# A change to a kernel

A Trainium2 kernel in raw Bass. Each change is traced through the code before it is run; then its result is given, and at the end why.

## The inputs

The reference program's inputs, by name, type and shape:

~~~text
L0_attn_x: float32 [4, 1024, 128]
L0_attn_Wq: float32 [128, 512]
L0_attn_Wkv: float32 [128, 1024]
L0_attn_Wout: float32 [512, 128]
L0_attn_lambda_q1: float32 [32]
L0_attn_lambda_k1: float32 [32]
L0_attn_lambda_q2: float32 [32]
L0_attn_lambda_k2: float32 [32]
L0_attn_gamma: float32 [64]
L0_ffn_sim_matrix: float32 [128, 16]
L0_ffn_gates: float32 [16]
L0_ffn_q_proj: float32 [16, 128, 64]
L0_ffn_k_proj: float32 [16, 128, 64]
L0_ffn_v_proj: float32 [16, 128, 64]
L0_ffn_o_proj: float32 [16, 64, 128]
~~~

## The kernel

This version passes the check below. Parts that the changes do not touch are left out, as marked.

~~~python
import math
from contextlib import ExitStack
import numpy as np
import concourse.bass as bass
from concourse import mybir
F32 = mybir.dt.float32
F16 = mybir.dt.float16
BF16 = mybir.dt.bfloat16
U32 = mybir.dt.uint32
ALU = mybir.AluOpType
ACT = mybir.ActivationFunctionType
AX = mybir.AxisListType
P = 128
B, T, C = 4, 1024, 128
NT = T // P
# ... lines 16 to 18 left out
STEPS = B * G
# ... lines 20 to 22 left out
HALF = T // 2
# ... lines 24 to 26 left out
LN_EPS = 1e-5
# ... lines 28 to 46 left out
E, DE = 16, 64
MASKED = -1e30
GATE_LEAST = 1e-12
# ... lines 50 to 55 stand in the diff
LAST_UNIT = STEPS * UNITS - 1
HALVES = 2 * STEPS
RSQ_SHIFT = 2.0 ** 30
RSQ_LEAST = 2.0 ** -64
# ... lines 60 to 67 left out
    half, rest = divmod(s - lag, 8)
# ... lines 69 to 87 left out
def block_kernel(nc, x, wq, wkv, wout, lq1, lk1, lq2, lk2, gamma, sim, gates, eq, ek, ev, eo, out):
    ctx = ExitStack()
    with ctx:
        stack_of = {"memory": ctx}
        def sb(name, shape, dt=F32):
            return stack_of["memory"].enter_context(nc.sbuf_tensor(name, shape, dt))
# ... lines 94 to 110 left out
        iota = sb("iota", [P, E])
# ... lines 112 to 120 left out
        gs = sb("gs", [P, 8, B * NT])
# ... lines 122 to 148 left out
        trans_ps = ps("trans_ps", [P, 2, 512])
        attn_ps = ps("attn_ps", [P, HALF])
        misc_ps = ps("misc_ps", [P, 512])
# ... lines 152 to 157 left out
        ew_split = sb("ew_split", [P, 2, E, 3 * DE], F16)
        eow_split = sb("eow_split", [P, 2, E // 2, C], F16)
        rw_all = sb("rw_all", [P, B * NT, E])
# ... lines 161 to 170 stand in the diff
        sb("up_to_prob_T", [P, (59 * 1024 - 56 * 1024 - 256) // 4 - 6])
        xs = sb("xs", [P, 2, E, C])
        gl = sb("gl", [P, 8, B * NT, E])
        xsT = sb("xsT", [P, X_BUFS, 2, E, P], F16)
        p2 = prob2[:, 2:4, :]
        p2T = sb("p2T", [P, NT, P])
        mx = prob2[:, 0:2, :].rearrange("p r (e d) -> p r e d", d=DE)
        mxT = sb("mxT", [P, 2, E // 2, P], F16)
        yo = prob1[:, 4, 0:2 * C].rearrange("p (r c) -> p r c", r=2)
        t_ps = ps("t_ps", [P, 2, 512])
        s2_ps = ps("s2_ps", [P, T])
        qkv_ps = ps("qkv_ps", [P, 512])
        qk_ps = ps("qk_ps", [P, 1024], F16)
        o2_ps = ps("o2_ps", [P, 512])
        y_ps = ps("y_ps", [P, 512])
        x_in, const_in = [sem(f"x_in{b}") for b in range(B)], sem("const_in")
# ... lines 187 to 201 left out
        cols_ok, attn_nT_ok, out_ok, resid_ok = (sem(n) for n in ("cols_ok", "attn_nT_ok", "out_ok", "resid_ok"))
# ... lines 203 to 205 left out
        g_top, w_scaled, w_hi, w_lo = sem("g_top"), sem("w_scaled"), sem("w_hi"), sem("w_lo")
        c2_v, c2_a, c2_p = sem("c2_v"), sem("c2_a"), sem("c2_p")
        g_sum, g_mean, g_c, g_sq, g_var, g_y, g_scale, g_nrm, g_n, g_T, g_A, g_V, g_lg, g_v, g_pool, g_seen, g_sub, g_root, g_ein, g_exp, g_kept, g_rec, rw_ok = (
            sem("g_" + n) for n in ("sum", "mean", "centred", "sq", "var", "y", "scale", "norm_in", "normed",
                                    "T", "A", "V", "lg", "v", "pool", "seen", "logit", "root", "exp_in", "exp", "kept", "rec", "rw"))
# ... lines 211 to 231 stand in the diff
        def misc_free(eng, s, it, first, last):
            kind, which = misc_fill_before(s, first, last)
# ... lines 234 to 241 left out
            else:
                eng.wait_ge(resid_ok, 4 * it + which + 1)
# ... lines 244 to 344 left out
        def _(pool):
# ... lines 346 to 414 left out
            def weights_low(n):
                e0, e1 = W_PARTS[n]
                pool.wait_ge(w_hi, n + 1)
                pool.tensor_tensor(ew_split[:, 1, e0:e1, :], ew[:, e0:e1, :], ew_split[:, 0, e0:e1, :], ALU.subtract).then_inc(w_lo, 1)
# ... lines 419 to 425 stand in the diff
                                   rw_all[:, bass.ds(m, 1), :].rearrange("p a e -> p e a").to_broadcast([P, E, C]),
                                   ALU.mult).then_inc(xs_ok, 1)
            pool_links = {}
            def link(ins, sm=g_pool):
                pool_links[sm.name] = pool_links.get(sm.name, 0) + 1
                ins.then_inc(sm, 1)
                pool.wait_ge(sm, pool_links[sm.name])
            def rows(x, b):
                return x[:, b * NT:(b + 1) * NT]
            def per_token(ap):
                return ap.unsqueeze(2).to_broadcast([P, NT, E])
            def polished(b, k_out, done):
                y, v, t = (rows(gs[:, k, :], b) for k in (4, 2, 5))
                link(pool.tensor_tensor(t, v, y, ALU.mult))
                link(pool.tensor_tensor(t, t, y, ALU.mult))
                link(pool.tensor_scalar(t, t, -0.5, 1.5, ALU.mult, ALU.add))
                link(pool.tensor_tensor(rows(gs[:, k_out, :], b), t, y, ALU.mult), done)
            def ln2_centre(b):
                pool.wait_ge(g_sq, NT * (b + 1))
                pool.wait_ge(g_mean, b + 1)
                pool.tensor_scalar(rows(gs[:, 2, :], b), rows(gs[:, 7, :], b), 1.0 / C, LN_EPS, ALU.mult, ALU.add).then_inc(g_var, 1)
                pool.tensor_tensor(rows(x2n, b), rows(resid, b), rows(gs[:, 1, :], b).unsqueeze(2).to_broadcast([P, NT, C]),
                                   ALU.add).then_inc(g_c, 1)
            def ln2_scale(b):
                pool.wait_ge(g_var, b + 1)
                pool.wait_ge(g_y, 4 * b + 2)
                polished(b, 0, g_scale)
                t, scale = rows(gs[:, 5, :], b), rows(gs[:, 0, :], b)
# ... lines 454 to 460 stand in the diff
                pool.wait_ge(g_y, 4 * b + 4)
                polished(b, 3, g_pool)
                out3 = rows(gs[:, 3, :], b)
                pool.tensor_scalar(out3, out3, RSQ_SHIFT ** 0.5, 1.0 / GATE_LEAST, ALU.mult, ALU.min).then_inc(g_root, 1)
            def gate_logit(b):
                pool.wait_ge(g_seen, b + 1)
                pool.tensor_tensor(rows(gl[:, 0, :, :], b), rows(gl[:, 1, :, :], b),
                                   sgate[:, :].unsqueeze(1).to_broadcast([P, NT, E]), ALU.subtract).then_inc(g_sub, 1)
            def gate_chosen(b):
                lg = rows(gl[:, 0, :, :], b)
                best = rows(top8, b)[:, :, 0:1].rearrange("p t a -> p (t a)")
                two, idx = rows(top2f, b), rows(top8i, b)
                one, zero = rows(gs[:, 1, :], b), rows(gs[:, 0, :], b)
                pool.wait_ge(g_top, tops(b) + 2 * NT)
                link(pool.tensor_scalar(one, best, 0.0, 1.0, ALU.max, ALU.mult))
                link(pool.tensor_scalar(rows(gl[:, 2, :, :], b), lg, 0.0, 1.0, ALU.max, ALU.mult))
                pool.tensor_tensor(rows(gl[:, 7, :, :], b), rows(gl[:, 2, :, :], b), per_token(one), ALU.subtract).then_inc(g_ein, 1)
                link(pool.tensor_scalar(zero, best, 0.0, float(E), ALU.is_gt, ALU.mult))
                link(pool.tensor_copy(two, idx[:, :, 0:2]))
# ... lines 480 to 486 stand in the diff
                    link(pool.tensor_scalar(same, same, 0.0, 1.0, ALU.is_equal, ALU.mult))
                link(pool.tensor_tensor(rows(gl[:, 4, :, :], b), rows(gl[:, 2, :, :], b), rows(gl[:, 3, :, :], b), ALU.add))
# ... lines 489 to 548 stand in the diff
                    gate_chosen(3)
                elif m == 20:
                    gate_kept(3)
# ... lines 552 to 554 left out
        def _(pe):
# ... lines 556 to 558 left out
            pe.matmul(misc_ps[:, 0:E], ones[:, :], small[:, 0, :], start=True, stop=True).then_inc(c2_p, 1)
# ... lines 560 to 684 left out
            def project(h):
                pe.wait_ge(attn_nT_ok, h + 1)
                for t in range(4):
                    mm = pe.matmul(misc_ps[:, t * P:(t + 1) * P], attn_nT[:, t, :], wo_sb[:, G - 1, :], start=True, stop=True)
# ... lines 689 to 695 stand in the diff
                        mm = pe.transpose(gate_ps(b, half)[:, t * P:(t + 1) * P], x2n[:, b * NT + half * 4 + t, :], ident[:, :])
                    mm.then_inc(g_T, 1)
            def gate_logits(b):
# ... lines 699 to 704 stand in the diff
                                       simn_split[:, w_part, :], start=k == 0, stop=k == 2)
                mm.then_inc(g_lg, 1)
            for bank in range(2):
                pe.wait_ge(probT_ok[bank], 8 * HALVES)
            pe.wait_ge(attnT_ok, HALVES - 1)
# ... lines 710 to 712 left out
            pe.wait_ge(resid_ok, HALVES - 2)
            transposed_rows(attnT, misc_ps)
            last_values(1)
            last_values(2)
# ... lines 717 to 745 stand in the diff
                    gate_logits(3)
            def tiles2(it, first, last):
                for t in range(NT + PART2_LAG if last else NT):
# ... lines 749 to 788 left out
                    def m_transposes(bank):
# ... lines 790 to 795 left out
                        for g in range(4):
                            e = 8 * bank + 2 * g
                            mm = pe.transpose(t_ps[:, bank, g * P:(g + 1) * P],
                                              mx[:, v % 2, e:e + 2, :].rearrange("p e d -> p (e d)"), ident[:, :])
                        mm.then_inc(mT_ps, 1)
                    if live(4):
# ... lines 802 to 807 stand in the diff
                            for n, (x_part, w_part) in enumerate(SPLIT_PRODUCTS):
                                mm = pe.matmul(y_ps[:, 0:C], mxT[:, x_part, g, :], eow_split[:, w_part, g, :],
                                               start=g == 0 and n == 0, stop=g == 7 and n == 2)
                        mm.then_inc(y_ok, 1)
                    if live(1):
# ... lines 813 to 819 left out
                        mm.then_inc(qkt_ps, 1)
                    experts(0)
                    p_transposes(0)
                    p_transposes(1)
# ... lines 824 to 831 stand in the diff
                        for k0 in range(0, keys, 512):
                            k1 = min(k0 + 512, keys)
# ... lines 834 to 841 left out
                    if live(2):
# ... lines 843 to 845 left out
                        pe.wait_ge(kv_read, m - 1)
                        pe.wait_ge(kv_first_ok, it + 1 if t >= 2 else it)
# ... lines 848 to 854 stand in the diff
                    experts(2)
                    experts(3)
# ... lines 857 to 862 left out
        def _(act):
# ... lines 864 to 906 left out
            def neg_mean(b):
                act.wait_ge(g_sum, b + 1)
                act.activation(gs[:, 1, b * NT:(b + 1) * NT], gs[:, 0, b * NT:(b + 1) * NT], ACT.Copy, scale=-1.0 / C).then_inc(g_mean, 1)
            def ln2_squares(m0, m1):
                act.wait_ge(g_mean, m0 // NT + 1)
                for m in range(m0, m1):
                    act.activation(x2n[:, m, :], resid[:, m, :], ACT.Square, bias=gs[:, 1, m:m + 1],
                                   accum_out=gs[:, 7, m:m + 1]).then_inc(g_sq, 1)
            def seed(b, ready, k):
                cols = slice(b * NT, (b + 1) * NT)
                rsqrt_seed(gs[:, 4, cols], gs[:, 3, cols], gs[:, 2, cols], ready, b + 1, g_y, 4 * b + k)
# ... lines 918 to 920 left out
            def weights_high(n):
                e0, e1 = W_PARTS[n]
                act.wait_ge(w_scaled, n // 2 + 1)
                act.activation(ew_split[:, 0, e0:e1, :], ew[:, e0:e1, :], ACT.Copy).then_inc(w_hi, 1)
# ... lines 925 to 928 left out
            def slots(it, first, last):
                end = LAST_SLOTS if last else SLOTS
                for s in range(end):
# ... lines 932 to 979 left out
                    if half is not None:
# ... lines 981 to 983 left out
                        act.activation(attnT[:, :], attn_ps[:, :], ACT.Copy).then_inc(attnT_ok, 1)
# ... lines 985 to 994 left out
            def gate_high(b, halves=(0, 1)):
                if b >= 2:
                    act.wait_ge(g_lg, b - 1)
                for half in halves:
# ... lines 999 to 1006 stand in the diff
                act.wait_ge(norm_P, h)
                act.activation(attn[:, :, :, :].rearrange("p t h d -> p (t h d)"), src, ACT.Copy).then_inc(attn_copied, 1)
                act.activation(attn_sq[:, :, :, :].rearrange("p t h d -> p (t h d)"), src, ACT.Square,
                               scale=DV ** -0.5).then_inc(attn_copied, 1)
            def root_seed(h):
                act.wait_ge(root_P, 5 * h)
                act.activation(tl[:, 5, :], sums[:, h % 4, 0, :], ACT.Copy, scale=RMS_EPS).then_inc(root_A, 1)
                act.wait_ge(stat_ok, h + 1)
                act.activation(tl[:, 1, :], tl[:, 0, :], ACT.Ln, bias=rms_least[:, :], scale=RMS_SHIFT).then_inc(root_A, 1)
                act.wait_ge(root_A, 3 * h + 2)
                act.activation(tl[:, 2, :], tl[:, 1, :], ACT.Exp, scale=-0.5).then_inc(root_A, 1)
            def columns_copy(h):
                act.wait_ge(cols_ok, h + 1)
                act.wait_ge(out_ok, h)
                act.activation(attn_nT[:, :, :].rearrange("p t q -> p (t q)"), misc_ps[:, :], ACT.Copy).then_inc(attn_nT_ok, 1)
            def x_high(m, r):
# ... lines 1023 to 1077 stand in the diff
                    gate_high(3, (m - 9,))
                elif m == 15:
                    gate_exp(3)
            def tiles2(it, first, last):
                for t in range(NT + PART2_LAG if last else NT):
# ... lines 1083 to 1088 left out
                    if live(1):
                        v = (t - 1) % NT
                        act.wait_ge(qkt_ps, m)
                        if not (first and t == 1):
                            act.wait_ge(s2_ok, m - 1)
                        act.activation(qkT[:, :, v * P:(v + 1) * P], qk_ps[:, 0:3 * P].rearrange("p (n q) -> p n q", n=3),
                                       ACT.Copy).then_inc(qkt_ok, 1)
                    if live(2):
# ... lines 1097 to 1101 left out
                        act.activation(p2T[:, 0:blocks, :], t_ps[:, 0, 0:blocks * P].rearrange("p (k q) -> p k q", k=blocks),
                                       ACT.Copy).then_inc(pT_A, 1)
# ... lines 1104 to 1112 left out
                    if live(3):
                        for bank in range(2):
# ... lines 1115 to 1117 left out
                            act.activation(mxT[:, 0, 4 * bank:4 * bank + 4, :],
                                           t_ps[:, bank, :].rearrange("p (g q) -> p g q", g=4), ACT.Copy).then_inc(mT_hi, 1)
                    if live(0):
                        if t == 1:
# ... lines 1122 to 1128 stand in the diff
                        act.activation(qs[:, t % 2, 0, 0:DE], qkv_ps[:, 0:DE], ACT.Copy, scale=DE ** -0.5 / WSCALE).then_inc(hi2, 1)
                        act.activation(qs[:, t % 2, 1, :].rearrange("p (n d) -> p n d", n=2),
                                       qkv_ps[:, DE:2 * DE].unsqueeze(1).to_broadcast([P, 2, DE]), ACT.Copy,
# ... lines 1132 to 1138 stand in the diff
            for it in range(1, B - 1):
                tiles2(it, False, False)
            tiles2(B - 1, False, True)
        @block.vector
        def _(dve):
            def newton(y, v, t, u, sm, base):
# ... lines 1145 to 1148 left out
                dve.tensor_scalar(u, u, -0.5, 1.5, ALU.mult, ALU.add).then_inc(sm, 1)
# ... lines 1150 to 1155 left out
            def link(ins, sm):
                links[sm.name] = links.get(sm.name, 0) + 1
                ins.then_inc(sm, 1)
                dve.wait_ge(sm, links[sm.name])
            def polished(y, v, t, u, sm, done=None):
                link(dve.tensor_tensor(t, v, y, ALU.mult), sm)
                link(dve.tensor_tensor(t, t, y, ALU.mult), sm)
                link(dve.tensor_scalar(t, t, -0.5, 1.5, ALU.mult, ALU.add), sm)
                link(dve.tensor_tensor(u, t, y, ALU.mult), done or sm)
# ... lines 1165 to 1202 left out
            def proj_low(part, j, src):
                kind, half = part[0], int(part[1])
                dve.wait_ge(high_ok[kind], 2 * j + half + 1)
                cols = slice(half * HALF, (half + 1) * HALF)
# ... lines 1207 to 1217 left out
            dve.tensor_reduce(lam[:, 0:2], lam_pr[:, :, :], AX.X, ALU.add).then_inc(lam_chain, 1)
# ... lines 1219 to 1224 left out
            for b in range(1, B):
                dve.wait_ge(ln_sq, b + 1)
                dve.tensor_reduce(stat[:, 0, b * NT:(b + 1) * NT], tiles(xsq[b]), AX.X, ALU.add).then_inc(ln_v, 1)
            dve.wait_ge(ln_v, 13)
            dve.tensor_scalar(stat[:, 2, NT:], stat[:, 0, NT:], 1.0 / C, LN_EPS, ALU.mult, ALU.add).then_inc(ln_v, 1)
# ... lines 1230 to 1232 left out
            def rows(x, b):
                return x[:, b * NT:(b + 1) * NT, :]
            def per_tile(k, b):
                return gs[:, k, b * NT:(b + 1) * NT]
# ... lines 1237 to 1261 stand in the diff
                r = LAST_UNIT % PROBS
                dve.tensor_tensor(prob1[:, r, :], prob1[:, r, :], prob2[:, LAST_UNIT % 4, :], ALU.add).then_inc(mix_ok, 1)
            def last_stat(h):
                dve.wait_ge(attn_copied, 2 * (h + 1))
                dve.wait_ge(root_P, 5 * h)
                dve.tensor_reduce(tl[:, 0, :].rearrange("p (h t) -> p h t", h=2),
                                  attn_sq[:, :, :, :].rearrange("p t h d -> p h t d"), AX.X, ALU.add).then_inc(stat_ok, 1)
            def last_root(h):
                dve.wait_ge(root_P, 5 * (h + 1))
                dve.wait_ge(norm_P, h)
                dve.reciprocal(tl[:, 6, :], tl[:, 4, :]).then_inc(root_V, 1)
            def last_add(h):
# ... lines 1274 to 1276 left out
                dve.tensor_tensor(rows4, rows4, misc_ps[:, :].rearrange("p (t c) -> p t c", t=4), ALU.add).then_inc(resid_ok, 1)
# ... lines 1278 to 1329 left out
            def gate_low(b, halves=(0, 1)):
                for half in halves:
                    dve.wait_ge(g_A, 2 * b + half + 1)
                    cols = slice(half * HALF, (half + 1) * HALF)
                    dve.tensor_tensor(x2T[:, b % 2, 1, cols], gate_ps(b, half), x2T[:, b % 2, 0, cols],
                                      ALU.subtract).then_inc(g_V, 1)
            def per_token(ap):
                return ap.unsqueeze(2).to_broadcast([P, NT, E])
            def per_expert(ap):
                return ap.unsqueeze(1).to_broadcast([P, NT, E])
            def gate_read(b):
                dve.wait_ge(g_root, b + 1)
                dve.wait_ge(g_lg, b + 1)
# ... lines 1343 to 1349 stand in the diff
                for t in range(b * NT, (b + 1) * NT):
                    dve.max(out=top8[:, t, :], in_=gl[:, 0, t, :]).then_inc(g_top, 1)
# ... lines 1352 to 1422 stand in the diff
                    gate_read(3)
                elif m == 14:
                    gate_top(3)
                elif m == 17:
                    gate_sums(3)
            def tiles2(it, first, last):
                for t in range(NT + PART2_LAG if last else NT):
# ... lines 1430 to 1442 left out
                    if live(2):
                        v = (t - 2) % NT
                        if v >= 4:
# ... lines 1446 to 1448 left out
                            dve.tensor_copy(p2T[:, 4:v + 1, :],
                                            t_ps[:, 1, 0:(v - 3) * P].rearrange("p (k q) -> p k q", k=v - 3)).then_inc(pT_V, 1)
                        else:
                            dve.sem_inc(pT_V, 1)
                    if live(1):
                        v = (t - 1) % NT
                        dve.wait_ge(s2_ok, m)
                        dve.tensor_reduce(nm2[:, v % 2:v % 2 + 1], s2_ps[:, 0:(v + 1) * P], AX.X, ALU.max, negate=True).then_inc(max2, 1)
                    if live(2):
                        v = (t - 2) % NT
                        dve.wait_ge(exp2, m - 1)
                        dve.reciprocal(rec2[:, v % 2:v % 2 + 1], sum2[:, v % 2:v % 2 + 1]).then_inc(rec2_ok, 1)
                        dve.wait_ge(pv2, m - 1)
# ... lines 1462 to 1468 stand in the diff
                    if live(3):
                        for bank in range(2):
# ... lines 1471 to 1474 left out
                    if live(0):
                        dve.wait_ge(hi2, 2 * (m + 1))
                        dve.wait_ge(kv_read, m + 1)
                        dve.scalar_tensor_tensor(out=qs[:, t % 2, 0, DE:2 * DE], in0=qkv_ps[:, 0:DE], scalar=DE ** -0.5 / WSCALE,
                                                 in1=qs[:, t % 2, 0, 0:DE], op0=ALU.mult, op1=ALU.subtract).then_inc(lo2, 1)
                        dve.scalar_tensor_tensor(out=qs[:, t % 2, 2, :].rearrange("p (n d) -> p n d", n=2),
# ... lines 1481 to 1488 stand in the diff
            tiles2(B - 1, False, True)
_INS = ["L0_attn_x", "L0_attn_Wq", "L0_attn_Wkv", "L0_attn_Wout", "L0_attn_lambda_q1", "L0_attn_lambda_k1",
# ... lines 1491 to 1505 left out
~~~

## The check

Each version is built for the chip and then run in the instruction-level simulator with its race detector on. The run must end, and the outputs must be finite and agree with the reference within bounds. A version can fail by a data race, a semaphore race, a deadlock, NaN or inf, wrong values, a read of memory that it has not written, or a refusal by the build. The simulator fills memory that was never written with NaN and refuses most reads of bytes that still belong to an earlier tile.

## Change 1, to the kernel above

~~~diff
--- before.py
+++ after.py
@@ -50,6 +50,7 @@
 WSCALE = 64.0
 PART2_LAG = 4
 X_AHEAD = 2
+TOGETHER = 3
 X_BUFS = 4
 SQUARES_FIRST = 5
 LAST_SLOTS = SLOTS + TRANS_LAG
@@ -161,10 +162,10 @@
         top8 = sb("top8", [P, B * NT, 8])
         top8i = sb("top8i", [P, B * NT, 8], U32)
         top2f = sb("top2f", [P, B * NT, 2])
-        kv2 = sb("kv2", [P, NT, 2 * DE])
+        v2 = sb("v2", [P, NT, DE])
         qkT = sb("qkT", [P, 3, T], F16)
         qs = sb("qs", [P, 2, 3, P], F16)
-        kv_first = sb("kv_first", [P, 2 * DE])
+        v_first = sb("v_first", [P, DE])
         nm2 = sb("nm2", [P, 2])
         sum2 = sb("sum2", [P, 2])
         rec2 = sb("rec2", [P, 2])
@@ -211,21 +212,19 @@
         xT_in = [sem(f"p2_xT_in{n}") for n in range(X_BUFS)]
         (xs_ok, xs_hi, xs_lo, qkv_ok, hi2, lo2, kv_read, kv_first_ok, qkt_ps, qkt_ok, s2_ok, max2, exp2, pT_ps,
          pT_A, pT_V, pv2, rec2_ok, mx_ok, mT_ps, mT_hi, mT_lo, y_ok, y_done) = (sem("p2_" + n) for n in (
-            "xs", "xs_hi", "xs_lo", "qkv", "hi", "lo", "kv_read", "kv_first", "qkt_ps", "qkt", "s", "max", "exp",
+            "xs", "xs_hi", "xs_lo", "qkv", "hi", "lo", "kv_read", "v_first", "qkt_ps", "qkt", "s", "max", "exp",
             "pT_ps", "pT_A", "pT_V", "pv", "rec", "mx", "mT_ps", "mT_hi", "mT_lo", "y", "y_done"))
         stored = [sem("stored0"), sem("stored1")]
         C2V = 12
         def gate_ps(b, half):
-            if b < 2:
-                return t_ps[:, half, :]
-            if b == 2:
-                return (y_ps[:, :], s2_ps[:, 512:1024])[half]
-            return s2_ps[:, 512:1024]
+            if b == 1:
+                return s2_ps[:, half * 512:(half + 1) * 512]
+            return t_ps[:, half, :] if b < TOGETHER else s2_ps[:, 512:1024]
         def logits_ps(b):
-            return (qkv_ps[:, :] if b == 0 else s2_ps[:, 512:1024])[:, 0:NT * E]
-        NORMED = (NT, NT + 1, NT + 2, NT + 3)
+            return qkv_ps[:, b * NT * E:(b + 1) * NT * E] if b < TOGETHER else s2_ps[:, 512:512 + NT * E]
+        NORMED = (NT, 2 * NT, 3 * NT, 3 * NT + 1)
         def tops(b):
-            return b * 2 * NT + 3 * (b > 0)
+            return b * 2 * NT + 3 * (b == TOGETHER)
         W_PARTS = ((0, 4), (4, 8), (8, 12), (12, 16))
         def act_scaled(units):
             return sum(n % 8 in ACT_SCALES or n == LAST_UNIT for n in range(units))
@@ -419,7 +418,7 @@
             def scale_by_experts(m):
                 if m % NT == 0:
                     pool.wait_ge(g_n, NORMED[m // NT])
-                    pool.wait_ge(rw_ok, m // NT + 1)
+                    pool.wait_ge(rw_ok, 1 + (m // NT) // TOGETHER)
                 if m >= 2:
                     pool.wait_ge(xs_lo, m - 1)
                 pool.tensor_tensor(xs[:, m % 2, :, :], x2n[:, bass.ds(m, 1), :].to_broadcast([P, E, C]),
@@ -454,7 +453,7 @@
                 link(pool.tensor_tensor(t, scale, scale, ALU.mult))
                 link(pool.tensor_tensor(t, t, rows(gs[:, 7, :], b), ALU.mult))
                 pool.tensor_scalar(rows(gs[:, 2, :], b), t, RSQ_SHIFT, RSQ_LEAST, ALU.mult, ALU.max).then_inc(g_nrm, 1)
-                pool.wait_ge(g_c, b)
+                pool.wait_ge(g_c, b - TOGETHER + 1)
                 pool.tensor_tensor(rows(x2n, b), rows(x2n, b), scale.unsqueeze(2).to_broadcast([P, NT, C]), ALU.mult).then_inc(g_n, 1)
             def norm_root(b):
                 pool.wait_ge(g_nrm, b + 1)
@@ -480,7 +479,7 @@
                 link(pool.tensor_tensor(two, two, zero.unsqueeze(2).to_broadcast([P, NT, 2]), ALU.add))
                 for n in range(2):
                     if n == 0:
-                        pool.wait_ge(g_ein, b + 1)
+                        pool.wait_ge(g_ein, 2)
                     same = rows(gl[:, 2 + n, :, :], b)
                     link(pool.tensor_tensor(same, iota[:, :].unsqueeze(1).to_broadcast([P, NT, E]),
                                             two[:, :, n:n + 1].to_broadcast([P, NT, E]), ALU.subtract))
@@ -489,60 +488,35 @@
                 link(pool.tensor_scalar(rows(gl[:, 2, :, :], b), lg, 0.0, 1.0, ALU.is_gt, ALU.mult))
                 link(pool.tensor_tensor(rows(gl[:, 5, :, :], b), rows(gl[:, 2, :, :], b), rows(gl[:, 4, :, :], b), ALU.add))
             def gate_kept(b):
-                pool.wait_ge(g_exp, b + 1)
+                pool.wait_ge(g_exp, 2)
                 pool.tensor_tensor(rows(gl[:, 1, :, :], b), rows(gl[:, 6, :, :], b), rows(gl[:, 5, :, :], b), ALU.mult).then_inc(g_kept, 1)
             def gate_weights(b):
-                pool.wait_ge(g_rec, b)
+                pool.wait_ge(g_rec, 1)
                 pool.tensor_tensor(rows(rw_all, b), rows(gl[:, 1, :, :], b), per_token(rows(gs[:, 1, :], b)), ALU.mult).then_inc(rw_ok, 1)
-            pool.wait_ge(g_n, NT)
-            weights_low(0)
-            pool.wait_ge(g_sub, 1)
-            weights_low(1)
             root(HALVES - 2)
             norm(HALVES - 2)
+            for n in range(TOGETHER):
+                pool.wait_ge(g_sub, n + 1)
+                weights_low(n)
             scale_by_experts(0)
-            weights_low(2)
-            ln2_centre(1)
-            pool.wait_ge(g_scale, 1)
-            pool_links[g_scale.name] = 1
-            ln2_scale(1)
             weights_low(3)
             root(HALVES - 1)
             scale_by_experts(1)
-            norm_root(1)
             pool.wait_ge(cols_ok, HALVES - 1)
             norm(HALVES - 1)
             scale_by_experts(2)
             pool.wait_ge(w_hi, 5)
             pool.tensor_tensor(eow_split[:, 1, :, :], eow[:, :, :], eow_split[:, 0, :, :], ALU.subtract).then_inc(w_lo, 1)
+            pool.wait_ge(g_scale, TOGETHER)
+            pool_links[g_scale.name] = TOGETHER
             for m in range(3, B * NT):
                 scale_by_experts(m)
-                if m == 3:
-                    gate_logit(1)
-                elif m == 4:
-                    gate_chosen(1)
-                    ln2_centre(2)
-                elif m == 5:
-                    ln2_scale(2)
-                elif m == 6:
-                    gate_kept(1)
-                elif m == 7:
-                    norm_root(2)
-                    gate_weights(1)
-                elif m == 8:
-                    gate_logit(2)
-                elif m == 9:
+                if m == 10:
                     ln2_centre(3)
-                elif m == 10:
-                    gate_chosen(2)
-                elif m == 11:
+                elif m == 12:
                     ln2_scale(3)
-                elif m == 12:
-                    gate_kept(2)
                 elif m == 13:
                     norm_root(3)
-                elif m == 14:
-                    gate_weights(2)
                 elif m == 16:
                     gate_logit(3)
                 elif m == 18:
@@ -689,7 +663,9 @@
                 mm.then_inc(out_ok, 1)
             def gate_transposes(b, halves=(0, 1)):
                 pe.wait_ge(g_n, NORMED[b])
-                if b:
+                if b == 2:
+                    pe.wait_ge(g_V, 2)
+                if b == TOGETHER:
                     pe.wait_ge(g_V, 2 * b + halves[0])
                 for half in halves:
                     for t in range(4):
@@ -699,6 +675,8 @@
                 pe.wait_ge(g_V, 2 * (b + 1))
                 if b == 0:
                     pe.wait_ge(c2_v, C2V)
+                else:
+                    pe.wait_ge(g_seen, b)
                 for t in range(NT):
                     for k, (x_part, w_part) in enumerate(SPLIT_PRODUCTS):
                         mm = pe.matmul(logits_ps(b)[:, t * E:(t + 1) * E], x2T[:, b % 2, x_part, t * P:(t + 1) * P],
@@ -717,29 +695,25 @@
             gate_logits(0)
             for kt in range(3, 6):
                 last_values(kt)
+            gate_transposes(1)
             pe.wait_ge(attn_copied, 2 * (HALVES - 1))
             columns(HALVES - 2)
             last_values(6)
             last_values(7)
+            gate_logits(1)
             project(HALVES - 2)
+            gate_transposes(2)
             pe.wait_ge(attnT_ok, HALVES)
             transposed_rows(attnT_last, trans_ps[:, 1, :])
+            gate_logits(2)
             pe.wait_ge(mask_ok, 6)
-            pe.wait_ge(g_seen, 1)
+            pe.wait_ge(g_seen, TOGETHER)
             def between(m, group):
-                if m == 0 and group == 1:
+                if m == 0 and group == 3:
                     pe.wait_ge(resid_ok, HALVES - 1)
                     columns(HALVES - 1)
-                    gate_transposes(1)
-                elif m == 0 and group == 3:
+                elif m == 1 and group == 3:
                     project(HALVES - 1)
-                    gate_logits(1)
-                elif m == 2 and group == 3:
-                    pe.wait_ge(resid_ok, HALVES)
-                    pe.wait_ge(g_seen, 2)
-                    gate_transposes(2)
-                elif m == 3 and group == 3:
-                    gate_logits(2)
                 elif m in (9, 10) and group == 3:
                     gate_transposes(3, (m - 9,))
                 elif m == 11 and group == 3:
@@ -802,6 +776,7 @@
                         pe.wait_ge(mT_lo, 2 * (m - 3))
                         if m == 4:
                             pe.wait_ge(w_lo, 5)
+                            pe.wait_ge(resid_ok, HALVES)
                         else:
                             pe.wait_ge(y_done, m - 4)
                         for g in range(8):
@@ -824,8 +799,8 @@
                     if live(1):
                         v = (t - 1) % NT
                         pe.wait_ge(qkt_ok, m)
-                        if m in (5, 13):
-                            pe.wait_ge(g_seen, 3 if m == 5 else 4)
+                        if m == 13:
+                            pe.wait_ge(g_seen, B)
                         if not (first and t == 1):
                             pe.wait_ge(exp2, m - 1)
                         keys = (v + 1) * P
@@ -848,7 +823,7 @@
                         if not (first and t == 2):
                             pe.wait_ge(mx_ok, m - 2)
                         for kb in range(v + 1):
-                            mm = pe.matmul(o2_ps[:, 0:2 * DE], p2T[:, kb, :], kv2[:, kb, :], start=kb == 0, stop=kb == v)
+                            mm = pe.matmul(o2_ps[:, 0:DE], p2T[:, kb, :], v2[:, kb, :], start=kb == 0, stop=kb == v)
                         mm.then_inc(pv2, 1)
                     m_transposes(0)
                     m_transposes(1)
@@ -999,8 +974,8 @@
                     act.wait_ge(g_T, 2 * b + half + 1)
                     act.activation(x2T[:, b % 2, 0, half * HALF:(half + 1) * HALF], gate_ps(b, half), ACT.Copy).then_inc(g_A, 1)
             def gate_exp(b):
-                cols = slice(b * NT, (b + 1) * NT)
-                act.wait_ge(g_ein, b + 1)
+                cols = slice(b * NT, max(b + 1, TOGETHER) * NT)
+                act.wait_ge(g_ein, 1 + b // TOGETHER)
                 act.activation(gl[:, 6, cols, :], gl[:, 7, cols, :], ACT.Exp).then_inc(g_exp, 1)
             def rows_copies(h, src):
                 act.wait_ge(rows_ok, h + 1)
@@ -1023,55 +998,51 @@
                 act.wait_ge(xs_ok, m + 1)
                 act.activation(xs_split[:, r, 0, :, :], xs[:, r, :, :], ACT.Copy).then_inc(xs_hi, 1)
             seed(0, g_var, 0)
+            neg_mean(1)
+            ln2_squares(NT, NT + 4)
+            gate_high(0)
+            seed(0, g_nrm, 2)
+            ln2_squares(NT + 4, 2 * NT)
+            rows_copies(HALVES - 2, misc_ps[:, :])
+            seed(1, g_var, 0)
+            root_seed(HALVES - 2)
+            neg_mean(2)
+            ln2_squares(2 * NT, 2 * NT + 4)
+            gate_high(1)
+            seed(1, g_nrm, 2)
+            ln2_squares(2 * NT + 4, 3 * NT)
+            columns_copy(HALVES - 2)
+            seed(2, g_var, 0)
             act.wait_ge(experts_in, 16 * 5)
             weights_scaled(0)
             weights_high(0)
-            gate_high(0)
-            seed(0, g_nrm, 2)
-            rows_copies(HALVES - 2, misc_ps[:, :])
-            weights_high(1)
-            root_seed(HALVES - 2)
-            neg_mean(1)
-            ln2_squares(NT, NT + 4)
-            columns_copy(HALVES - 2)
-            gate_exp(0)
+            gate_high(2)
+            seed(2, g_nrm, 2)
             act.wait_ge(pv_ok, 8 * HALVES)
             act.wait_ge(mix_ok, STEPS * UNITS)
             act.activation(attnT_last, attn_ps[:, :], ACT.Copy).then_inc(attnT_ok, 1)
-            ln2_squares(NT + 4, 2 * NT)
+            weights_high(1)
             weights_scaled(1)
+            rows_copies(HALVES - 1, trans_ps[:, 1, :])
             weights_high(2)
-            rows_copies(HALVES - 1, trans_ps[:, 1, :])
+            gate_exp(0)
+            weights_high(3)
             x_high(0, 0)
-            weights_high(3)
-            seed(1, g_var, 0)
             root_seed(HALVES - 1)
-            seed(1, g_nrm, 2)
             act.activation(eow[:, :, :], eow[:, :, :], ACT.Copy, scale=WSCALE).then_inc(w_scaled, 1)
             x_high(1, 1)
             act.wait_ge(w_scaled, 3)
             act.activation(eow_split[:, 0, :, :], eow[:, :, :], ACT.Copy).then_inc(w_hi, 1)
-            columns_copy(HALVES - 1)
-            gate_high(1)
             def extra(m):
                 if m == 0:
-                    neg_mean(2)
-                    ln2_squares(2 * NT, 3 * NT)
-                elif m == 1:
-                    gate_exp(1)
-                    seed(2, g_var, 0)
-                elif m == 2:
-                    seed(2, g_nrm, 2)
-                    gate_high(2)
-                elif m == 3:
+                    columns_copy(HALVES - 1)
+                elif m == 4:
                     neg_mean(3)
                     ln2_squares(3 * NT, 3 * NT + 4)
-                elif m == 4:
+                elif m == 5:
                     ln2_squares(3 * NT + 4, 4 * NT)
-                elif m == 6:
+                elif m == 7:
                     seed(3, g_var, 0)
-                elif m == 7:
-                    gate_exp(2)
                 elif m == 8:
                     seed(3, g_nrm, 2)
                 elif m in (9, 10):
@@ -1122,7 +1093,7 @@
                             if not first:
                                 act.wait_ge(pv2, m - 1)
                             act.wait_ge(kv_read, m)
-                            act.activation(kv2[:, 0, :], kv_first[:, :], ACT.Copy).then_inc(kv_first_ok, 1)
+                            act.activation(v2[:, 0, :], v_first[:, :], ACT.Copy).then_inc(kv_first_ok, 1)
                         act.wait_ge(qkv_ok, m + 1)
                         if not (first and t < 2):
                             act.wait_ge(qkt_ps, m - 1)
@@ -1132,7 +1103,7 @@
                                        scale=1.0 / WSCALE).then_inc(hi2, 1)
                         if t == 0 and not first:
                             act.wait_ge(kv_first_ok, it)
-                        act.activation(kv_first[:, :] if t == 0 else kv2[:, t, :], qkv_ps[:, DE:3 * DE],
+                        act.activation(v_first[:, :] if t == 0 else v2[:, t, :], qkv_ps[:, 2 * DE:3 * DE],
                                        ACT.Copy, scale=1.0 / WSCALE).then_inc(kv_read, 1)
                         extra(m)
             tiles2(0, True, False)
@@ -1237,25 +1208,25 @@
             def ln2_sum(b):
                 dve.wait_ge(resid_ok, 2 * G * (b + 1))
                 dve.tensor_reduce(per_tile(0, b), rows(resid, b), AX.X, ALU.add).then_inc(g_sum, 1)
-            def ln2_variance():
-                dve.wait_ge(g_sq, NT)
-                dve.tensor_scalar(per_tile(2, 0), per_tile(7, 0), 1.0 / C, LN_EPS, ALU.mult, ALU.add).then_inc(g_var, 1)
-            def ln2_root():
-                dve.wait_ge(g_var, 1)
-                dve.wait_ge(g_y, 2)
-                polished(per_tile(4, 0), per_tile(2, 0), per_tile(5, 0), per_tile(0, 0), g_v, g_scale)
-            def ln2_normed():
-                for m in range(NT):
+            def ln2_variance(b):
+                dve.wait_ge(g_sq, NT * (b + 1))
+                dve.tensor_scalar(per_tile(2, b), per_tile(7, b), 1.0 / C, LN_EPS, ALU.mult, ALU.add).then_inc(g_var, 1)
+            def ln2_root(b):
+                dve.wait_ge(g_var, b + 1)
+                dve.wait_ge(g_y, 4 * b + 2)
+                polished(per_tile(4, b), per_tile(2, b), per_tile(5, b), per_tile(0, b), g_v, g_scale)
+            def ln2_normed(b):
+                for m in range(b * NT, (b + 1) * NT):
                     dve.tensor_scalar(x2n[:, m, :], resid[:, m, :], gs[:, 1, m:m + 1], gs[:, 0, m:m + 1],
                                       ALU.add, ALU.mult).then_inc(g_n, 1)
-            def norm_squares():
-                link(dve.tensor_tensor(per_tile(5, 0), per_tile(0, 0), per_tile(0, 0), ALU.mult), g_v)
-                link(dve.tensor_tensor(per_tile(5, 0), per_tile(5, 0), per_tile(7, 0), ALU.mult), g_v)
-                link(dve.tensor_scalar(per_tile(2, 0), per_tile(5, 0), RSQ_SHIFT, RSQ_LEAST, ALU.mult, ALU.max), g_nrm)
-            def norm_root():
-                dve.wait_ge(g_y, 4)
-                polished(per_tile(4, 0), per_tile(2, 0), per_tile(5, 0), per_tile(3, 0), g_v)
-                link(dve.tensor_scalar(per_tile(3, 0), per_tile(3, 0), RSQ_SHIFT ** 0.5, 1.0 / GATE_LEAST, ALU.mult, ALU.min), g_root)
+            def norm_squares(b):
+                link(dve.tensor_tensor(per_tile(5, b), per_tile(0, b), per_tile(0, b), ALU.mult), g_v)
+                link(dve.tensor_tensor(per_tile(5, b), per_tile(5, b), per_tile(7, b), ALU.mult), g_v)
+                link(dve.tensor_scalar(per_tile(2, b), per_tile(5, b), RSQ_SHIFT, RSQ_LEAST, ALU.mult, ALU.max), g_nrm)
+            def norm_root(b):
+                dve.wait_ge(g_y, 4 * b + 4)
+                polished(per_tile(4, b), per_tile(2, b), per_tile(5, b), per_tile(3, b), g_v)
+                link(dve.tensor_scalar(per_tile(3, b), per_tile(3, b), RSQ_SHIFT ** 0.5, 1.0 / GATE_LEAST, ALU.mult, ALU.min), g_root)
             def last_mix():
                 dve.wait_ge(scaled_A, act_scaled(LAST_UNIT + 1))
                 dve.wait_ge(mix_ok, LAST_UNIT)
@@ -1343,7 +1314,7 @@
                 link(dve.tensor_tensor(rows(gl[:, 1, :, :], b), logits_ps(b).rearrange("p (t e) -> p t e", t=NT),
                                        per_token(per_tile(3, b)), ALU.mult), g_seen)
             def gate_top(b):
-                if b == 0:
+                if b < TOGETHER:
                     dve.tensor_tensor(rows(gl[:, 0, :, :], b), rows(gl[:, 1, :, :], b), per_expert(sgate[:, :]),
                                       ALU.subtract).then_inc(g_sub, 1)
                 dve.wait_ge(g_sub, b + 1)
@@ -1352,71 +1323,79 @@
                 dve.wait_ge(g_top, tops(b) + NT)
                 for t in range(b * NT, (b + 1) * NT):
                     dve.max_index(out=top8i[:, t, :], in_max=top8[:, t, :], in_values=gl[:, 0, t, :]).then_inc(g_top, 1)
-            def gate_chosen(b):
-                lg = rows(gl[:, 0, :, :], b)
-                best = rows(top8, b)[:, :, 0:1].rearrange("p t a -> p (t a)")
-                two, idx = rows(top2f, b), rows(top8i, b)
-                link(dve.tensor_scalar(per_tile(1, b), best, 0.0, None, ALU.max), g_v)
-                link(dve.scalar_tensor_tensor(out=rows(gl[:, 7, :, :], b), in0=lg, scalar=0.0, in1=per_token(per_tile(1, b)),
+            NTA = TOGETHER * NT
+            def tokens_of(ap):
+                return ap.unsqueeze(2).to_broadcast([P, NTA, E])
+            def chosen_together():
+                def plane(k):
+                    return gl[:, k, 0:NTA, :]
+                one, zero = gs[:, 1, 0:NTA], gs[:, 0, 0:NTA]
+                best = top8[:, 0:NTA, 0:1].rearrange("p t a -> p (t a)")
+                two = top2f[:, 0:NTA, :]
+                link(dve.tensor_scalar(one, best, 0.0, None, ALU.max), g_v)
+                link(dve.scalar_tensor_tensor(out=plane(7), in0=plane(0), scalar=0.0, in1=tokens_of(one),
                                               op0=ALU.max, op1=ALU.subtract), g_ein)
-                dve.tensor_scalar(per_tile(0, b), best, 0.0, float(E), ALU.is_gt, ALU.mult).then_inc(g_top, 1)
-                dve.wait_ge(g_top, 2 * NT + 1)
-                link(dve.tensor_copy(two, idx[:, :, 0:2]), g_v)
-                link(dve.tensor_tensor(two, two, per_tile(0, b).unsqueeze(2).to_broadcast([P, NT, 2]), ALU.add), g_v)
+                dve.tensor_scalar(zero, best, 0.0, float(E), ALU.is_gt, ALU.mult).then_inc(g_top, 1)
+                dve.wait_ge(g_top, 2 * NTA + 1)
+                link(dve.tensor_copy(two, top8i[:, 0:NTA, 0:2]), g_v)
+                link(dve.tensor_tensor(two, two, zero.unsqueeze(2).to_broadcast([P, NTA, 2]), ALU.add), g_v)
                 for n in range(2):
-                    dve.tensor_tensor(rows(gl[:, 2 + n, :, :], b), per_expert(iota[:, :]),
-                                      two[:, :, n:n + 1].to_broadcast([P, NT, E]), ALU.is_equal).then_inc(g_top, 1)
-                dve.wait_ge(g_top, 2 * NT + 3)
-                link(dve.tensor_tensor(rows(gl[:, 4, :, :], b), rows(gl[:, 2, :, :], b), rows(gl[:, 3, :, :], b), ALU.add), g_v)
-                link(dve.scalar_tensor_tensor(out=rows(gl[:, 5, :, :], b), in0=lg, scalar=0.0, in1=rows(gl[:, 4, :, :], b),
+                    dve.tensor_tensor(plane(2 + n), iota[:, :].unsqueeze(1).to_broadcast([P, NTA, E]),
+                                      two[:, :, n:n + 1].to_broadcast([P, NTA, E]), ALU.is_equal).then_inc(g_top, 1)
+                dve.wait_ge(g_top, 2 * NTA + 3)
+                link(dve.tensor_tensor(plane(4), plane(2), plane(3), ALU.add), g_v)
+                link(dve.scalar_tensor_tensor(out=plane(5), in0=plane(0), scalar=0.0, in1=plane(4),
                                               op0=ALU.is_gt, op1=ALU.add), g_v)
-            def gate_weights(b):
-                dve.wait_ge(g_exp, b + 1)
-                link(dve.tensor_tensor(rows(gl[:, 1, :, :], b), rows(gl[:, 6, :, :], b), rows(gl[:, 5, :, :], b), ALU.mult), g_v)
-                link(dve.tensor_reduce(per_tile(0, b), rows(gl[:, 1, :, :], b), AX.X, ALU.add), g_v)
-                link(dve.reciprocal(per_tile(1, b), per_tile(0, b)), g_v)
-                link(dve.tensor_tensor(rows(rw_all, b), rows(gl[:, 1, :, :], b), per_token(per_tile(1, b)), ALU.mult), rw_ok)
+                dve.wait_ge(g_exp, 1)
+                link(dve.tensor_tensor(plane(1), plane(6), plane(5), ALU.mult), g_v)
+                link(dve.tensor_reduce(zero, plane(1), AX.X, ALU.add), g_v)
+                link(dve.reciprocal(one, zero), g_v)
+                link(dve.tensor_tensor(rw_all[:, 0:NTA, :], plane(1), tokens_of(one), ALU.mult), rw_ok)
             def x_low(m, r):
                 dve.wait_ge(xs_hi, m + 1)
                 dve.tensor_tensor(xs_split[:, r, 1, :, :], xs[:, r, :, :], xs_split[:, r, 0, :, :],
                                   ALU.subtract).then_inc(xs_lo, 1)
             def gate_sums(b):
-                dve.wait_ge(g_kept, b)
+                dve.wait_ge(g_kept, 1)
                 link(dve.tensor_reduce(per_tile(0, b), rows(gl[:, 1, :, :], b), AX.X, ALU.add), g_v)
                 dve.reciprocal(per_tile(1, b), per_tile(0, b)).then_inc(g_rec, 1)
-            ln2_variance()
-            ln2_root()
-            ln2_normed()
-            norm_squares()
+            ln2_variance(0)
+            ln2_root(0)
+            ln2_normed(0)
+            norm_squares(0)
             gate_low(0)
-            norm_root()
+            norm_root(0)
             gate_read(0)
             last_stat(HALVES - 2)
             gate_top(0)
+            ln2_variance(1)
             last_root(HALVES - 2)
-            gate_chosen(0)
-            gate_weights(0)
+            ln2_root(1)
+            ln2_normed(1)
+            norm_squares(1)
+            gate_low(1)
+            norm_root(1)
+            ln2_variance(2)
+            gate_read(1)
+            ln2_root(2)
+            ln2_normed(2)
+            norm_squares(2)
+            gate_top(1)
             last_add(HALVES - 2)
+            gate_low(2)
+            norm_root(2)
+            gate_read(2)
+            gate_top(2)
+            chosen_together()
             last_stat(HALVES - 1)
             x_low(0, 0)
             last_root(HALVES - 1)
             x_low(1, 1)
             def extra(m):
-                if m == 0:
-                    gate_low(1)
+                if m == 2:
                     last_add(HALVES - 1)
-                elif m == 1:
-                    gate_top(1)
+                elif m == 3:
                     ln2_sum(3)
-                elif m == 3:
-                    gate_low(2)
-                    gate_sums(1)
-                elif m == 4:
-                    gate_read(2)
-                elif m == 6:
-                    gate_top(2)
-                elif m == 9:
-                    gate_sums(2)
                 elif m in (10, 11):
                     gate_low(3, (m - 10,))
                 elif m == 12:
@@ -1462,7 +1441,7 @@
                         dve.wait_ge(rec2_ok, m - 1)
                         if not (first and t < 4):
                             dve.wait_ge(mT_ps, 2 * (m - 3))
-                        dve.scalar_tensor_tensor(out=mx[:, v % 2, :, :], in0=o2_ps[:, DE:2 * DE].unsqueeze(1).to_broadcast([P, E, DE]),
+                        dve.scalar_tensor_tensor(out=mx[:, v % 2, :, :], in0=o2_ps[:, 0:DE].unsqueeze(1).to_broadcast([P, E, DE]),
                                                  scalar=rec2[:, v % 2:v % 2 + 1],
                                                  in1=rw_all[:, bass.ds(m - 2, 1), :].rearrange("p a e -> p e a").to_broadcast([P, E, DE]),
                                                  op0=ALU.mult, op1=ALU.mult).then_inc(mx_ok, 1)
@@ -1481,8 +1460,6 @@
                                                  in0=qkv_ps[:, DE:2 * DE].unsqueeze(1).to_broadcast([P, 2, DE]), scalar=1.0 / WSCALE,
                                                  in1=qs[:, t % 2, 1, :].rearrange("p (n d) -> p n d", n=2),
                                                  op0=ALU.mult, op1=ALU.subtract).then_inc(lo2, 1)
-                        if m == 0:
-                            gate_read(1)
             tiles2(0, True, False)
             for it in range(1, B - 1):
                 tiles2(it, False, False)
~~~

### Trace

1. Hunks in order.
- Constants: `TOGETHER = 3`.
- SBUF: `kv2 [P, NT, 2*DE]` becomes `v2 [P, NT, DE]`, and `kv_first` becomes `v_first [P, DE]`. The spacer `up_to_prob_T` is not in any hunk.
- PSUM: `gate_ps` uses t_ps for b=0 and 2, s2_ps for b=1, and the upper s2_ps for b=3. `logits_ps` puts b=0..2 in three 128-column pieces of qkv_ps. `NORMED` is (8,16,24,25); `tops` is changed.
- Pool: the gate work of batches 1 and 2 is removed. Counts change on g_c, g_ein, g_exp, g_rec, rw_ok and g_scale.
- PE: gate transposes and logits 1 and 2 move before tiles2. columns and project of the last half move later. There is a new `resid_ok` wait at m=4. PV uses 64 columns.
- ACT: LN2 of batch 2 and its seeds move to the prelude, where those of batch 1 already stood; `gate_exp(0)` covers 24 tiles.
- DVE: the LN2 helpers take b, `chosen_together` works on 24 tiles, and mx reads `o2_ps[:, 0:DE]`.

2. g_n: DVE `ln2_normed(0..2)` gives 8, 16, 24, and Pool `ln2_scale(3)` gives 25. `pool.wait_ge(g_c, b - TOGETHER + 1)` is 1, met by the single `ln2_centre(3)`. g_scale: DVE adds three, Pool waits for 3 and sets its link count to 3, so its link waits for 4. g_var, g_nrm and g_root each get three from DVE and one from Pool. Consistent.

3. g_top: gate_top(0) waits 8 and ends at 16; gate_top(1) waits 24 and ends at 32; gate_top(2) waits 40 and ends at 48. `chosen_together` reaches 49 and waits `2*NTA+1` = 49, then 51 against `2*NTA+3` = 51. tops(3) = 48+3 = 51, so b=3 waits 59 and Pool waits 67. g_ein and g_exp: the first is for 24 tiles, the second for b=3, and Pool waits 2. rw_ok: m//8 of 0, 1 and 2 wait 1, while 3 waits 2. g_rec and g_kept are 1 each. These counts agree.

4. PSUM. Does logits(1) collide with DVE reading logits(0) in the same qkv_ps bank? `pe.wait_ge(g_seen, b)` orders it, and `start` clears only bits, with each earlier group already complete. Transposes(2) reuse t_ps after `pe.wait_ge(g_V, 2)`; DVE raises g_V only after g_A, so both readers of batch 0 are finished. x2T[0] is rewritten after `act.wait_ge(g_lg, b - 1)` = 1. tiles2 starts after `g_seen` 3. If y_ps is the old misc_ps bank, its first use at m=4 waits `resid_ok, HALVES`. No fault is found here.

5. Deadlock over the prelude. DVE reaches last_root(HALVES-2) after variance(1). ACT's seed(1, g_var) waits for that variance and then runs root_seed, so Pool root completes. PE transposes(1) need g_n 16, which needs g_y 6 from that seed. PE columns(HALVES-2) needs Pool norm, which now stands before the weights_low loop. ACT columns_copy, then seed(2), needs variance(2), which precedes ln2_root(2). gate_high(2) needs g_n 24, which follows from that. attnT_last waits pv_ok, for values PE has issued before gate_transposes(2). gate_exp(0) needs g_ein from chosen_together, which then waits g_exp 1; nothing between them needs DVE. Pool scale(0) needs rw_ok 1, and x_high(0) follows it. PE's m=0 columns come right after qkv_ok 1 and wait for nothing behind extra(0), so extra(0) columns_copy is served, and project follows at m=1. No cycle among the printed waits.

6. Value path: `v2` takes `qkv_ps[:, 2*DE:3*DE]`, the V columns. PV writes `o2_ps[:, 0:DE]` and mx reads the same columns. v_first is copied into v2[:,0] under the kv_read wait. K still travels through qs. The rename leaves no visible reader of the old names.

7. Space: does the smaller v2 move anything? In bytes before the change: ew_split 12288, eow_split 4096, rw_all 2048, top8 1024, top8i 1024, top2f 256, kv2 4096, qkT 6144, qs 1536, kv_first 512. That is 33024. The spacer expression subtracts 56*1024+256 = 57600 and 6 words, the 6 words being nm2, sum2 and rec2. The remaining 24576 matches ew 12288, eow 4096 and x2T 8192, whose declarations are left out. So, counted without padding, the spacer starts at 57624, is 2792 long, and ends at 60416 = 59*1024, where its name says prob_T starts.
After the change kv2 and kv_first shrink by 2048+256 = 2304, and the spacer expression is the same. Counted the same way, xs then starts at 58112 and gl moves from 76800 to 74496.

8. What lies there? The prob_T declaration is left out. All eight key tiles of a 512-query half must be resident, since PE waits `probT_ok` 8*HALVES on both banks and only then runs last_values up to 7. Eight tiles of 512 columns at 4 bytes (fp32, or an fp16 pair) are 16384 bytes, which would fill 60416..76800, exactly where xs lay. gl used to start just past it. Now gl's first 2304 bytes fall on prob_T's last 2304.

9. Are those bytes still live when gl is written? `gate_read(0)` writes gl plane 1, rows of b=0: gl bytes 2048..2560, absolute 76544..77056, so 256 bytes inside prob_T's tail. `gate_top(0)` writes plane 0, absolute 74496..75008. In a key-tile-major layout tile 7 starts at 74752, so these are the end of tile 6, the start of tile 7 and the end of tile 7.
PE runs last_values(6) and (7) after columns(HALVES-2). Its wait is left out, but it needs rows normalised through last_root, which DVE issues after gate_top(0). The overwrite therefore precedes the reads, and those bytes hold gate logits in place of probabilities for the last half. In an fp16 high-then-low layout tile 5 would also be touched, with no order against last_values(5), which would be a race, and stray halves could even read as NaN.

10. xs(0) at 58112 is written only after rw_ok. By then gate_logits(2) has run on PE, behind every last_values, so prob_T itself is dead. What else lay in 58112..60416 is not shown. p2T and mxT also move down, and their first writes are in tiles2, later still.

11. Weighing: semaphore counts, PSUM reuse and the order of waits hold on the printed lines. The fault is the unadjusted spacer, which moves gl onto the tail of prob_T while last_values(6) and (7) have yet to read it. With a key-tile-major fp32 prob_T the accesses are ordered through last_root and norm, so a data race is the less likely form. A data race is second, depending on the hidden layout. The forecast is a failure by wrong values, with real doubt because prob_T's size is inferred.

Verdict before the run: it gives wrong values (chance of passing: 27 in 100).

### Result

The version passed the check.

## Why change 1 passed

A near version failed with a data race:

~~~text
PsumBankConflict: PSUM bank conflict (core 0): PE WRITE(qkv_ps) and the earlier DVE READ(qkv_ps) both use PSUM bank 4, partitions 0-31, and nothing orders them: the earlier instruction is DVE instruction #1626 and engine PE is only synchronized with DVE instructions through #1625.
Prior Instruction I-19359 : DVE TensorTensor wait:S[g_lg]>=2 out=[dt.float32@gl_set+640:[[4096, 128], [1, 128]]] in=[dt.float32@qkv_ps_set+128:[[512, 128], [1, 128]], dt.float32@gs_set+104:[[256, 128], [1, 8], [0, 16]]] op=AluOpType.mult  update:S[g_seen]++1
[cut]
~~~

From that version to this one:

~~~diff
--- before.py
+++ after.py
@@ -1461,6 +1461,4 @@
                                                  in1=qs[:, t % 2, 1, :].rearrange("p (n d) -> p n d", n=2),
                                                  op0=ALU.mult, op1=ALU.subtract).then_inc(lo2, 1)
-                        if m == 0:
-                            gate_read(1)
             tiles2(0, True, False)
             for it in range(1, B - 1):
~~~

The likeliest break was moving the logits of batches 0 to 2 into one bank, qkv_ps, which the second part's projections then overwrite. Code keeps it right. DVE's three calls `gate_read(0)`, `gate_read(1)` and `gate_read(2)` each raise g_seen, and PE passes `pe.wait_ge(g_seen, TOGETHER)` before tiles2. Every logits read has therefore finished before any later qkv_ps write. Between batches, `pe.wait_ge(g_seen, b)` does the same.

The near version differs only by a leftover `gate_read(1)` at m == 0, after the two lo2 instructions. The message fits it: inputs `qkv_ps_set+128` and `gs_set+104`, output `gl_set+640` (plane 1, batch 1), with wait g_lg>=2. The prelude's `gate_read(1)` is covered by the g_seen wait, so the late copy must be meant. PE was synchronized through #1625, likely the last lo2 instruction; #1626 is the read just after it. Nothing makes PE wait for that read before writing qkv_ps again.

The rule comes from the message and the PSUM page: two engines on one bank and quadrant need an order. The old kernel kept b=1 logits in `s2_ps[:, 512:1024]`, so the late read there did not touch qkv_ps.

On a chip. No chip run of this version is shown, and a pass in the simulator leaves that open.

The trace in hindsight. Step 8 went wrong: "Eight tiles of 512 columns at 4 bytes" gave prob_T 16384 bytes with no printed shape behind them. The 2304-byte shift in step 7 is recounted correctly (2048 + 256), but it is only a shift. The printed spacer expression and its name suggest at most where prob_T starts, not where it ends, and `pe.wait_ge(probT_ok[bank], 8 * HALVES)` is a count, not a size. Step 9 then treated the inferred overlap as a finding, and step 11 built its forecast on it while noting that the size was inferred. The passing run shows no harmful overlap under the check; the layout itself is not shown.

Step 1 skipped the last hunk, the removal of `gate_read(1)`, and no step counted g_seen in full: three in the prelude and one for batch 3, giving 4, which is B for `pe.wait_ge(g_seen, B)`. A retained late call would also have brought that count to 4 early. Step 4 did close the main PSUM risk with g_seen 3.

To carry over. When work moves from a loop into a prelude and its PSUM result moves to a bank the loop reuses, check that the old call is gone from the loop and that the writer waits for every remaining read.
